# Split-precision key and query projections in the attention layer's rounds, with the row staging buffer moved into the layer output buffer

A Trainium2 kernel in raw Bass, reviewed for correctness before it was run.

## The reference

~~~python
import numpy as np
import jax
import jax.numpy as jnp
def _softmax(x, axis=-1):
    return jax.nn.softmax(x, axis=axis)
def _gelu(x):
    return jax.nn.gelu(x, approximate=True)
def _silu(x):
    return jax.nn.silu(x)
def _sigmoid(x):
    return jax.nn.sigmoid(x)
def _layernorm(x, axis=-1, eps=1e-05):
    m = jnp.mean(x, axis=axis, keepdims=True)
    v = jnp.var(x, axis=axis, keepdims=True)
    return (x - m) / jnp.sqrt(v + eps)
def _scatter_add(tgt, idx, src, axis=0):
    return tgt.at[idx].add(src)
def _segment_sum(src, seg, n):
    return jax.ops.segment_sum(src, seg, n)
kernel_name = 'mk_adj_preln_d2_adj_r2_7d0e90'
def setup_inputs(seed: int=0):
    np.random.seed(seed)
    _w = jnp.asarray
    def _rec_inputs():
        import jax
        import jax.numpy as jnp
        _gk = jax.random.key(seed)
        x = 7.22e-05 + 1 * jax.random.normal(jax.random.fold_in(_gk, 1), (16, 512, 128), jnp.float32)
        _a = jax.random.bernoulli(jax.random.fold_in(_gk, 2), 0.03125, (512, 512))
        _a = jnp.logical_or(_a, jnp.swapaxes(_a, -1, -2))
        _a = jnp.logical_or(_a, jnp.eye(512, dtype=bool))
        _af = _a.astype(jnp.float32)
        _af = _af * jax.random.uniform(jax.random.fold_in(_gk, 3), (512, 512), jnp.float32, 0.05, 0.000976562)
        adj = _af
        return (x, adj)
    x, adj = _rec_inputs()
    def _L0_gnn_setup():
        import jax, jax.numpy as jnp
        import numpy as np
        N_STEPS = 8
        SPATIAL_SCALE = 1.0
        key = jax.random.key(seed)
        ks = jax.random.split(key, 6)
        B, N, D = (32, 512, 128)
        x = jax.random.normal(ks[0], (B, N, D), dtype=jnp.float32)
        adj_mx = jax.random.uniform(ks[1], (N, N), dtype=jnp.float32) / N
        alpha_train = jnp.ones((N,), dtype=jnp.float32)
        w = jnp.eye(D, dtype=jnp.float32) + 0.01 * jax.random.normal(ks[2], (D, D), dtype=jnp.float32)
        d = jax.random.uniform(ks[3], (D,), dtype=jnp.float32)
        fc_in_w = jax.random.normal(ks[4], (D, D), dtype=jnp.float32) * (1.0 / np.sqrt(D))
        fc_in_b = jnp.zeros((D,), dtype=jnp.float32)
        return {'x': x, 'adj_mx': adj_mx, 'alpha_train': alpha_train, 'w': w, 'd': d, 'fc_in_w': fc_in_w, 'fc_in_b': fc_in_b, 'vt': 0}
    _L0_gnn_all = _L0_gnn_setup()
    _L0_gnn_in = {k: v for k, v in _L0_gnn_all.items() if k in ('alpha_train', 'w', 'd', 'fc_in_w', 'fc_in_b')}
    del _L0_gnn_all
    def _L1_gnn_setup():
        import jax, jax.numpy as jnp
        import numpy as np
        EPS_LN = 1e-05
        def _layernorm(x, g, b):
            mu = x.mean(-1, keepdims=True)
            var = ((x - mu) ** 2).mean(-1, keepdims=True)
            return (x - mu) / jnp.sqrt(var + EPS_LN) * g + b
        key = jax.random.key(seed)
        B, N, D, H = (4, 1024, 128, 4)
        hid = int(D * 2.0)
        ks = jax.random.split(key, 12)
        x = jax.random.normal(ks[0], (B, N, D), jnp.float32)
        Au = jax.random.uniform(ks[1], (N, N)) < 0.004
        A = jnp.logical_or(Au, Au.T)
        A = A.at[jnp.arange(N), jnp.arange(N)].set(False)
        Af = A.astype(jnp.float32)
        deg = Af.sum(axis=1)
        L = jnp.diag(deg) - Af
        adjacency = Af + jnp.eye(N, dtype=jnp.float32)
        s = lambda k, sh, f: jax.random.normal(k, sh, jnp.float32) * f
        sc = 1.0 / np.sqrt(D)
        Wc = s(ks[2], (D, D), sc)
        bc = jnp.zeros((D,), jnp.float32)
        Wq = s(ks[3], (D, D), sc)
        Wk = s(ks[4], (D, D), sc)
        Wv = s(ks[5], (D, D), sc)
        Wo = s(ks[6], (D, D), sc)
        bo = jnp.zeros((D,), jnp.float32)
        W1 = s(ks[7], (D, hid), sc)
        b1 = jnp.zeros((hid,), jnp.float32)
        W2 = s(ks[8], (hid, D), 1.0 / np.sqrt(hid))
        b2 = jnp.zeros((D,), jnp.float32)
        g1 = jnp.ones((D,), jnp.float32)
        be1 = jnp.zeros((D,), jnp.float32)
        g2 = jnp.ones((D,), jnp.float32)
        be2 = jnp.zeros((D,), jnp.float32)
        g3 = jnp.ones((D,), jnp.float32)
        be3 = jnp.zeros((D,), jnp.float32)
        return dict(x=x, L=L, adjacency=adjacency, Wc=Wc, bc=bc, g1=g1, be1=be1, Wq=Wq, Wk=Wk, Wv=Wv, Wo=Wo, bo=bo, g2=g2, be2=be2, W1=W1, b1=b1, W2=W2, b2=b2, g3=g3, be3=be3)
    _L1_gnn_all = _L1_gnn_setup()
    _L1_gnn_in = {k: v for k, v in _L1_gnn_all.items() if k in ('Wc', 'bc', 'g1', 'be1', 'Wq', 'Wk', 'Wv', 'Wo', 'bo', 'g2', 'be2', 'W1', 'b1', 'W2', 'b2', 'g3', 'be3')}
    del _L1_gnn_all
    return {'x': x, 'adj': adj, 'L0_gnn_alpha_train': _L0_gnn_in['alpha_train'], 'L0_gnn_w': _L0_gnn_in['w'], 'L0_gnn_d': _L0_gnn_in['d'], 'L0_gnn_fc_in_w': _L0_gnn_in['fc_in_w'], 'L0_gnn_fc_in_b': _L0_gnn_in['fc_in_b'], 'L1_gnn_Wc': _L1_gnn_in['Wc'], 'L1_gnn_bc': _L1_gnn_in['bc'], 'L1_gnn_g1': _L1_gnn_in['g1'], 'L1_gnn_be1': _L1_gnn_in['be1'], 'L1_gnn_Wq': _L1_gnn_in['Wq'], 'L1_gnn_Wk': _L1_gnn_in['Wk'], 'L1_gnn_Wv': _L1_gnn_in['Wv'], 'L1_gnn_Wo': _L1_gnn_in['Wo'], 'L1_gnn_bo': _L1_gnn_in['bo'], 'L1_gnn_g2': _L1_gnn_in['g2'], 'L1_gnn_be2': _L1_gnn_in['be2'], 'L1_gnn_W1': _L1_gnn_in['W1'], 'L1_gnn_b1': _L1_gnn_in['b1'], 'L1_gnn_W2': _L1_gnn_in['W2'], 'L1_gnn_b2': _L1_gnn_in['b2'], 'L1_gnn_g3': _L1_gnn_in['g3'], 'L1_gnn_be3': _L1_gnn_in['be3']}
def reference(x, adj, L0_gnn_alpha_train, L0_gnn_w, L0_gnn_d, L0_gnn_fc_in_w, L0_gnn_fc_in_b, L1_gnn_Wc, L1_gnn_bc, L1_gnn_g1, L1_gnn_be1, L1_gnn_Wq, L1_gnn_Wk, L1_gnn_Wv, L1_gnn_Wo, L1_gnn_bo, L1_gnn_g2, L1_gnn_be2, L1_gnn_W1, L1_gnn_b1, L1_gnn_W2, L1_gnn_b2, L1_gnn_g3, L1_gnn_be3):
    import jax
    import jax.numpy as jnp
    def _L0_gnn_ref(x, adj_mx, alpha_train, w, d, fc_in_w, fc_in_b, vt):
        import jax, jax.numpy as jnp
        import numpy as np
        N_STEPS = 8
        SPATIAL_SCALE = 1.0
        x0 = jax.lax.stop_gradient(x)
        h = jnp.einsum('bnd,ed->bne', x, fc_in_w) + fc_in_b
        alph = jax.nn.sigmoid(alpha_train)[:, None]
        d_clamped = jnp.clip(d, 0.0, 1.0)
        w_eff = w * d_clamped @ w.T
        dt = jnp.float32(SPATIAL_SCALE / N_STEPS)
        def euler_step(h, _):
            ax = jnp.einsum('nm,bmd->bnd', adj_mx, h)
            f = alph * 0.5 * (ax - h) + h @ w_eff - h + x0
            return (h + dt * f, None)
        h, _ = jax.lax.scan(euler_step, h, None, length=N_STEPS)
        return h
    def _L1_gnn_ref(x, L, adjacency, Wc, bc, g1, be1, Wq, Wk, Wv, Wo, bo, g2, be2, W1, b1, W2, b2, g3, be3):
        import jax, jax.numpy as jnp
        import numpy as np
        EPS_LN = 1e-05
        def _layernorm(x, g, b):
            mu = x.mean(-1, keepdims=True)
            var = ((x - mu) ** 2).mean(-1, keepdims=True)
            return (x - mu) / jnp.sqrt(var + EPS_LN) * g + b
        B, N, D = x.shape
        H = 4
        hd = D // H
        eig = jnp.linalg.eigvalsh(L)
        lam_max = eig[-1] + 1e-08
        L_norm = 2.0 * L / lam_max - jnp.eye(N, dtype=L.dtype)
        xp = jnp.einsum('mn,bnf->bmf', L_norm, x)
        h = xp @ Wc + bc
        h = _layernorm(h, g1, be1)
        h = jax.nn.relu(h)
        x1 = h + x
        q = (x1 @ Wq).reshape(B, N, H, hd).transpose(0, 2, 1, 3)
        k = (x1 @ Wk).reshape(B, N, H, hd).transpose(0, 2, 1, 3)
        v = (x1 @ Wv).reshape(B, N, H, hd).transpose(0, 2, 1, 3)
        scores = jnp.einsum('bhnd,bhmd->bhnm', q, k) / np.sqrt(hd).astype(np.float32)
        scores = jnp.where(adjacency[None, None] > 0, scores, jnp.float32(-1000000000.0))
        attn = jax.nn.softmax(scores, axis=-1)
        o = jnp.einsum('bhnm,bhmd->bhnd', attn, v)
        o = o.transpose(0, 2, 1, 3).reshape(B, N, D)
        o = o @ Wo + bo
        x2 = _layernorm(x1 + o, g2, be2)
        m = jax.nn.gelu(x2 @ W1 + b1, approximate=False) @ W2 + b2
        return _layernorm(x2 + m, g3, be3)
    h = jnp.maximum(_layernorm(x, axis=-1), 0.0)
    x = x + _L0_gnn_ref(h, adj, L0_gnn_alpha_train, L0_gnn_w, L0_gnn_d, L0_gnn_fc_in_w, L0_gnn_fc_in_b, 0)
    h = jnp.maximum(_layernorm(x, axis=-1), 0.0)
    x = x + _L1_gnn_ref(h, adj, adj, L1_gnn_Wc, L1_gnn_bc, L1_gnn_g1, L1_gnn_be1, L1_gnn_Wq, L1_gnn_Wk, L1_gnn_Wv, L1_gnn_Wo, L1_gnn_bo, L1_gnn_g2, L1_gnn_be2, L1_gnn_W1, L1_gnn_b1, L1_gnn_W2, L1_gnn_b2, L1_gnn_g3, L1_gnn_be3)
    return x
_drawn_inputs = setup_inputs
def setup_inputs(seed=0):
    import zlib
    import numpy as np
    out = dict(_drawn_inputs(seed))
    spreads = {'L0_gnn_alpha_train': (1.0, 0.6),
     'L0_gnn_fc_in_b': (0.0, 0.1),
     'L1_gnn_bc': (0.0, 0.1),
     'L1_gnn_g1': (1.0, 0.2),
     'L1_gnn_be1': (0.0, 0.1),
     'L1_gnn_bo': (0.0, 0.1),
     'L1_gnn_g2': (1.0, 0.2),
     'L1_gnn_be2': (0.0, 0.1),
     'L1_gnn_b1': (0.0, 0.318),
     'L1_gnn_b2': (0.0, 0.1),
     'L1_gnn_g3': (1.0, 0.2),
     'L1_gnn_be3': (0.0, 0.1)}
    factors = {}
    for name, (base, spread) in spreads.items():
        noise = np.random.default_rng([zlib.crc32(name.encode()), seed]).standard_normal(out[name].shape)
        drawn = base * np.exp(spread * noise) if base else spread * noise
        out[name] = jnp.asarray(drawn.astype(out[name].dtype))
    for name, factor in factors.items():
        out[name] = (out[name] * factor).astype(out[name].dtype)
    return out
~~~

## The kernel before

This version passed the check below.

Parts that the change does not touch are left out, as marked.

~~~python
from contextlib import ExitStack
from math import comb
import concourse.bass as bass
from concourse import mybir
F32 = mybir.dt.float32
F32R = mybir.dt.float32r
BF16 = mybir.dt.bfloat16
ALU = mybir.AluOpType
ACT = mybir.ActivationFunctionType
AX = mybir.AxisListType
BATCH, N, D = 16, 512, 128
P = 128
NT = N // P
STEPS = 8
DT = 1.0 / STEPS
HEADS = 4
HD = D // HEADS
HID = 2 * D
HT = HID // P
EPS = 1e-5
GROUP = 3
MASKED = 1e30
TINY = 1e-15
BC, G1, BE1, BO, G2, BE2, B2, G3, BE3 = range(9)
ROWS = 9
UNITS = NT * HEADS
# ... lines 27 to 46 left out
PAIRS = BATCH // 2
ROW_PLACES = ("T1a", "T2a", "C0a", "C1a", "T1b", "T2b", "C0b", "C2b")
SQUARES = (ROW_PLACES,) * 5 + (ROW_PLACES[:NT],)
TRACES = (("T0a", "C3a"),) * 5 + (("T0a",),)
LAST_SQUARED = len(SQUARES) - 1
SQUARINGS = sum(len(rows) for rows in SQUARES) // NT
LAM_PAIR, KEY_PAIR = LAST_SQUARED + 1, LAST_SQUARED + 2
SHIFT = 0.45
SHIFTED = range(1, SQUARINGS - 4)
assert KEY_PAIR == PAIRS - 1 and 2.0 ** (SQUARINGS - len(SHIFTED)) * (2 / (1 - SHIFT)) ** len(SHIFTED) >= 2.0 ** 16
def scale_steps(q):
    return 6 + NT if q in SHIFTED else 3
def scales_until(q):
    return sum(scale_steps(i) for i in range(q))
class Shared:
    pass
def two_layers(nc, x, adj, alpha, w, d, fc_w, fc_b, Wc, bc, g1, be1, Wq, Wk, Wv, Wo, bo, g2, be2, W1, b1, W2, b2,
# ... lines 64 to 66 left out
    with ExitStack() as whole:
        def tensor(ctx, name, shape, dt=F32):
            return ctx.enter_context(nc.sbuf_tensor(name, shape, dt))
        def sem(name):
            return whole.enter_context(nc.semaphore(name))
        psum = [whole.enter_context(nc.psum_tensor(f"bank{i}", [P, N], F32)) for i in range(8)]
        waited = (sem("dve_waited"), sem("pool_waited"))
        y = tensor(whole, "y", [P, BATCH * N])
        with ExitStack() as early:
            adjT = tensor(early, "adjT", [P, NT, N])
        L_lo = tensor(whole, "L_lo", [P, NT, N], F32R)
        mask = tensor(whole, "mask", [P, NT, N], BF16)
        ident = tensor(whole, "ident", [P, P])
        ones = tensor(whole, "ones", [P, P])
        exponent = tensor(whole, "exponent", [P, NT])
        two_over_lam = tensor(whole, "two_over_lam", [P, 1])
        one = Shared()
        one.row_in = tensor(whole, "row_in", [1, ROWS, D])
        one.bc_all = tensor(whole, "bc_all", [P, ROWS, D])
        one.Wcs = tensor(whole, "W_c", [P, D])
        one.Wqs = tensor(whole, "W_q", [P, D])
        one.Wks = tensor(whole, "W_k", [P, D])
        one.Wvs = tensor(whole, "W_v", [P, D])
        one.Wos = tensor(whole, "W_o", [P, D])
        one.W1s = tensor(whole, "W1s", [P, HID])
        one.W2s = tensor(whole, "W2s", [P, HT, D])
        one.b1s = tensor(whole, "b1s", [P, HT])
        one.stats = tensor(whole, "stats_a", [P, NT, 6])
        one.mv = tensor(whole, "mv_a", [P, NT, 2])
        one.var_eps = tensor(whole, "ve_a", [P, NT])
        one.rstd = [tensor(whole, f"rstd_a{i}", [P, NT]) for i in range(2)]
        one.minus_one = tensor(whole, "minus_one", [P, NT])
        one.mean_rstd = tensor(whole, "mean_rstd_a", [P, NT])
        one.shift = [tensor(whole, f"shift_a{i}", [P, NT]) for i in range(2)]
        one.h = [tensor(whole, f"h{i}", [P, NT, D]) for i in range(2)]
        one.y, one.Lnorm, one.ident, one.exponent = y, adjT, ident, exponent
        one.dve_waited, one.pool_waited = waited
        one.L_lo = L_lo
        one.b_stats, one.b_mv = tensor(whole, "stats_b", [P, NT, 6]), tensor(whole, "mv_b", [P, NT, 2])
        one.b_var_eps, one.b_rstd = tensor(whole, "ve_b", [P, NT]), tensor(whole, "rstd_b", [P, NT])
        one.v = [tensor(whole, "v_0", [P, NT, D]), None]
        with ExitStack() as early:
            one.S = tensor(early, "S", [P, NT, N])
            one.Sq = [tensor(early, f"Sq{i}", [P, NT, N], F32R) for i in range(2)]
            one.B = tensor(early, "B", [P, GROUP, GROUP, D])
            one.powers = tensor(early, "powers", [P, STEPS + 1, D + 1])
            one.U_rows = tensor(early, "U_rows", [GROUP, N])
            one.w_in, one.fc_in, one.wT, one.dwT = (tensor(early, n, [P, D]) for n in ("w_in", "fc_in", "wT", "dwT"))
        one.q_parts, one.k_parts = (tensor(whole, n, [P, 2, N], F32R) for n in ("q_parts", "k_parts"))
        one.q_stack, one.k_stack = [None, None], [None, None]
        one.q_stack[0], one.k_stack[0] = (tensor(whole, f"{n}_stack0", [P, HEADS, N], F32R) for n in "qk")
# ... lines 118 to 122 left out
        one.bounce = [[nc.dram_tensor(f"bounce_{n}{i}", (2, P, N), F32, kind="Internal").ap() for i in range(2)]
                      for n in "qk"]
        one.rows_loaded = sem("rows_loaded")
        one.weights_loaded = sem("weights_loaded")
        one.mlp_loaded = sem("mlp_loaded")
        one.rows_spread = sem("rows_spread")
# ... lines 129 to 174 left out
def flat(t):
    return t[:, :, :].rearrange("p t d -> p (t d)")
def products(left, right):
    (left_hi, left_lo), (right_hi, right_lo) = left, right
    return (left_hi, right_hi), (left_hi, right_lo), (left_lo, right_hi)
# ... lines 180 to 184 left out
def conv_out(act, one, bank, b):
    act.wait_ge(one.conv_psum, b + 1)
    act.activation(one.convT[:, :], bank[:, :], ACT.Copy).then_inc(one.conv_ready, 1)
def conv_weights(pe, one, bank, b):
    pe.wait_ge(one.conv_ready, b + 1)
# ... lines 190 to 193 left out
def z_out(dve, one, bank, b):
    dve.wait_ge(one.z_psum, b + 1)
    at_least(dve, one.z_std_ready, b)
    dve.tensor_tensor(out=one.z[:, :, :], in0=bank[:, :].rearrange("p (t d) -> p t d", d=D),
                      in1=all_tiles(one, BC), op=ALU.add).then_inc(one.z_ready, 1)
def moments(dve, b, source, stats, stats_sem, mv, mv_sem, used_sem, used, dve_waited):
    at_least(dve, mv_sem, b)
    for t in range(NT):
# ... lines 202 to 212 left out
def z_moments(dve, one, b):
    dve.wait_ge(one.z_ready, b + 1)
    moments(dve, b, lambda t: one.z[:, t, :], one.b_stats, one.b_stats_ready, one.b_mv, one.b_mv_ready,
            one.z_std_ready, b, one.dve_waited)
def standardise(dve, out, source, mv, rstd, done):
    for t in range(NT):
        last = dve.tensor_scalar(out[:, t, :], source[:, t, :], mv[:, t, 0:1], rstd[:, t:t + 1],
# ... lines 220 to 242 left out
def x1_transpose(pe, one, bank, b, s):
    pe.wait_ge(one.x1_ready, b + 1)
    for t in range(NT):
        last = pe.transpose(bank[:, t * P:(t + 1) * P], one.x1[s][:, t, :], one.ident[:, :])
    last.then_inc(one.x1T_psum, 1)
def x1T_out(act, one, bank, b):
    act.wait_ge(one.x1T_psum, b + 1)
    at_least(act, one.v_psum, b)
    act.activation(one.x1T[:, :], bank[:, :], ACT.Copy).then_inc(one.x1T_ready, 1)
def k_product(pe, one, bank, b):
    pe.wait_ge(one.x1T_ready, b + 1)
    pe.matmul(bank[:, :], one.Wks[:, :], one.x1T[:, :], start=True, stop=True).then_inc(one.k_psum, 1)
def q_product(pe, one, bank, b):
    pe.matmul(bank[:, :], one.Wqs[:, :], one.x1T[:, :], start=True, stop=True).then_inc(one.q_psum, 1)
def v_product(pe, one, bank, b):
    for t in range(NT):
# ... lines 259 to 261 left out
def k_hi_out(act, one, bank, b, s, half):
    act.wait_ge(one.k_psum, b + 1)
    if not (isinstance(b, int) and b == 0):
        act.wait_ge(one.k_written[1 - s], 16 * (half + s))
    act.activation(one.k_parts[:, 0, :], bank[:, :], ACT.Copy).then_inc(one.k_hi_ready, 1)
def q_hi_out(act, one, bank, b, s, half):
    act.wait_ge(one.q_psum, b + 1)
    if not (isinstance(b, int) and b == 0):
        act.wait_ge(one.q_written[1 - s], 16 * (half + s))
    act.activation(one.q_parts[:, 0, :], bank[:, :], ACT.Copy, scale=-float(HD) ** -0.5).then_inc(one.q_hi_ready, 1)
def k_lo_out(dve, one, bank, b):
    dve.wait_ge(one.k_hi_ready, b + 1)
    dve.tensor_tensor(out=one.k_parts[:, 1, :], in0=bank[:, :], in1=one.k_parts[:, 0, :].bitcast(F32),
                      op=ALU.subtract).then_inc(one.k_lo_ready, 1)
def q_lo_out(dve, one, bank, b):
    dve.wait_ge(one.q_hi_ready, b + 1)
    dve.scalar_tensor_tensor(out=one.q_parts[:, 1, :], in0=bank[:, :], scalar=-float(HD) ** -0.5,
                             in1=one.q_parts[:, 0, :].bitcast(F32), op0=ALU.mult,
                             op1=ALU.subtract).then_inc(one.q_lo_ready, 1)
def v_out(act, one, bank, b, s):
    act.wait_ge(one.v_psum, b + 1)
    act.activation(flat(one.v[s]), bank[:, :], ACT.Copy).then_inc(one.v_copied, 1)
def stack(sp, one, b, s, half):
    both = ((one.k_stack, one.k_lo_ready, one.k_parts, one.k_written, (0, 1, 0, 1)),
# ... lines 286 to 296 left out
def layer0(nc, whole, tensor, sem, psum, x_dram, adj, alpha, w, d, fc_w, fc_b, rows, weights, mlp, one,
           y, adjT, mask, ident, ones, exponent, two_over_lam, waited):
    dve_waited, pool_waited = waited
    with ExitStack() as ctx:
# ... lines 301 to 313 left out
        W = powers[:, 1, 0:D]
        B = one.B
        B_parts = [sb(f"B_{part}", [P, GROUP, GROUP, D], F32R) for part in ("hi", "lo")]
        U = sb("U", [P, NT, GROUP])
# ... lines 318 to 411 left out
        SQ_BANK = psum[7]
# ... lines 413 to 421 left out
        with nc.Block() as block:
            @block.sync
            def _(sp):
# ... lines 425 to 427 left out
                def load_layer1_weights():
# ... lines 429 to 431 left out
                    for tile, source in zip((one.Wcs, one.Wqs, one.Wks, one.Wvs, one.Wos), weights):
                        sp.dma_start(tile[:, :], source).then_inc(one.weights_loaded, 16)
                    W1, W2, b1 = mlp
                    sp.dma_start(one.W1s[:, :], W1).then_inc(one.mlp_loaded, 16)
# ... lines 436 to 508 left out
            def _(pe):
# ... lines 510 to 522 left out
                def power(k):
                    pe.wait_ge(power_ready, k)
                    pe.matmul(psum[5][:, 0:D + 1], W, powers[:, k - 1, :], start=True,
                              stop=True).then_inc(power_psum, 1)
                def node_power(mt, parts, psum_sem):
                    for k in range(NT):
                        for n, (left, right) in enumerate(products(Pn_parts, parts)):
# ... lines 530 to 566 left out
                pe.wait_ge(B_step, STEPS + 1)
                pe.wait_ge(one.rows_loaded, 16 * ROWS)
                row_flat = one.row_in[:, :, :].rearrange("o r d -> o (r d)")
                for c in range(3):
# ... lines 571 to 649 left out
                def early(p, place):
# ... lines 651 to 662 left out
                    if step == (0, "Y0_1"):
                        pe.wait_ge(one.weights_loaded, 16 * 5)
                        pe.wait_ge(lam_step, 6 + NT)
                        for k in range(NT):
# ... lines 667 to 738 left out
            def _(act):
# ... lines 740 to 746 left out
                for mt in range(NT):
                    act.wait_ge(adjT_psum, mt + 1)
                    act.activation(adjT[:, mt, :], psum[mt][:, :], ACT.Copy).then_inc(adjT_ready, 1)
                for mt in range(NT):
                    act.wait_ge(P_ready, NT + mt + 1)
                    act.activation(Pn_parts[0][:, mt, :], Pn[:, mt, :], ACT.Copy).then_inc(Pn_hi_ready, 1)
                for mt in range(NT):
                    act.wait_ge(PT_psum, mt + 1)
                    act.activation(PT_parts[0][:, mt, :], psum[mt][:, :], ACT.Copy).then_inc(PT_hi_ready, 1)
                def enter(b, s):
                    act.wait_ge(ln_pool, 4 * b + 4)
# ... lines 758 to 764 left out
                    act.wait_ge(x0_ready, b + 1)
                    act.activation(x0_parts[0][:, :, :], x0[:, :, :], ACT.Copy).then_inc(x0_hi_ready, 1)
                for mt in range(NT):
                    if mt == NT - 1:
                        enter(0, 0)
                    act.wait_ge(P2_psum, mt + 1)
                    act.activation(P2T_parts[0][:, mt, :], psum[mt][:, :], ACT.Copy).then_inc(PT_hi_ready, 1)
                act.wait_ge(B_step, STEPS + 1 + n_B)
                act.activation(B_parts[0][:, :, :, :], B[:, :, :, :], ACT.Copy).then_inc(B_hi_ready, 1)
                for mt in range(NT):
                    act.wait_ge(P3_psum, mt + 1)
                    act.activation(P3T_parts[0][:, mt, :], psum[mt][:, :], ACT.Copy).then_inc(PT_hi_ready, 1)
                def T_hi(m, b):
                    act.wait_ge(T_psum[m], b + 1)
                    act.activation(T_parts[m][0], psum[4 + m][:, :], ACT.Copy).then_inc(T_hi_ready[m], 1)
                def square_out(p, place):
                    squaring = squaring_at(p, place)
# ... lines 782 to 788 left out
                def C2_hi(b, s):
                    act.wait_ge(C_ready, NT * (b + 1))
                    at_least(act, Y0_psum, b - s)
                    act.activation(pair_parts[0][:, :, s, :], C2[:, :, :], ACT.Copy).then_inc(C2_hi_ready, 1)
                def Y1_hi(p, half):
                    if half == 0:
                        act.wait_ge(Y1_psum, 2 * p)
                    act.wait_ge(Y1_ready, 2 * p - 1 + half)
                    act.activation(pair_parts[0][:, 2 * half:2 * half + 2, :, :], C1[:, 2 * half:2 * half + 2, :, :],
                                   ACT.Copy).then_inc(Y1_hi_ready, 1)
                def pair(p):
                    a, b = 2 * p, 2 * p + 1
# ... lines 801 to 856 left out
            def _(dve):
                def power_out(k):
# ... lines 859 to 861 left out
                    else:
                        dve.tensor_copy(powers[:, k, :], psum[5][:, 0:D + 1]).then_inc(power_ready, 1)
                def turned_lo(mt, parts, count):
                    dve.wait_ge(PT_hi_ready, count)
                    dve.tensor_tensor(out=parts[1][:, mt, :], in0=psum[mt][:, :],
                                      in1=parts[0][:, mt, :].bitcast(F32), op=ALU.subtract).then_inc(PT_lo_ready, 1)
                dve.wait_ge(setup_psum, turned_small)
                dve.tensor_copy(small[:, :], psum[6][:, 0:NT + 2]).then_inc(dve_setup, 1)
# ... lines 870 to 1006 left out
                def Y1_lo(p, half):
                    dve.wait_ge(Y1_hi_ready, 2 * p - 1 + half)
                    dve.tensor_tensor(out=pair_parts[1][:, 2 * half:2 * half + 2, :, :],
                                      in0=C1[:, 2 * half:2 * half + 2, :, :],
                                      in1=pair_parts[0][:, 2 * half:2 * half + 2, :, :].bitcast(F32),
                                      op=ALU.subtract).then_inc(Y1_lo_ready, 1)
                def y_out(p, half):
                    dve.wait_ge(Y0_psum, 2 * p - 1 + half)
# ... lines 1015 to 1018 left out
                def early(p, at):
# ... lines 1020 to 1032 left out
                    if step == (0, "lam"):
# ... lines 1034 to 1049 left out
                        for t in range(NT):
                            own = adjT[:, t, t * P:(t + 1) * P]
                            dve.tensor_tensor(out=own, in0=own, in1=ident[:, :], op=ALU.subtract).then_inc(lam_step, 1)
                    if step == (0, "z0"):
                        z_out(dve, one, SQ_BANK, 0)
# ... lines 1055 to 1185 left out
                    for nt in range(NT):
                        dve.wait_ge(bias_psum, nt + 1)
                        dve.tensor_copy(bias[:, nt, :, :].rearrange("p i d -> p (i d)"), psum[nt][:, 0:GROUP * D]
                                        ).then_inc(bias_ready, 1)
                x0_lo(0)
                for mt in range(NT):
                    turned_lo(mt, P3T_parts, 2 * NT + mt + 1)
                dve.wait_ge(B_hi_ready, 1)
                dve.tensor_tensor(out=B_parts[1][:, :, :, :], in0=B[:, :, :, :],
                                  in1=B_parts[0][:, :, :, :].bitcast(F32), op=ALU.subtract).then_inc(B_lo_ready, 1)
                for p in range(PAIRS + 1):
                    pair(p)
AT_X1, AT_X1T, AT_X1T_OUT, AT_K, AT_Q, AT_K_HI, AT_Q_HI, AT_K_LO, AT_Q_LO = 1, 2, 2, 3, 4, 3, 4, 4, 5
AT_V, AT_V_OUT = 14, 14
AT_CONV, AT_CONV_OUT, AT_Z, AT_Z_OUT, AT_Z_MOMENTS, AT_Z_STD = 6, 9, 10, 11, 12, 14
AT_Y_MOMENTS, AT_H = 9, (11, 12, 13)
AT_RINV, AT_SPREAD, AT_SPREAD_OUT, AT_O, AT_PROJ, AT_Z2 = 0, 3, 4, 8, 11, 12
AT_Z2_MOMENTS, AT_Z2_STD = 3, 5
TURN_LAG = 3
VALUES_LAG = 7
VALUES_STEP = 2
DVE_COPIES = (0, 7, 11, 13, 15)
AT_TRANSPOSE, AT_PRODUCTS = ((BATCH, 6), (BATCH, 9)), ((BATCH + 1, 2), (BATCH + 1, 5))
AT_W1_HI, AT_X2T_HI = (BATCH, 4), ((BATCH, 7), (BATCH, 10), (BATCH + 1, 3), (BATCH + 1, 6))
AT_HIDDEN = ((BATCH + 1, 2), (BATCH + 1, 5))
# ... lines 1211 to 1213 left out
AT_L_HI, AT_L_LO = (1, 1), (1, 2)
RING = 4
TURNED = 8
STACKS = 4
def copied(by_dve, batch, unit):
    mine = [u for u in range(UNITS) if (u in DVE_COPIES) == by_dve]
    return len(mine) * batch + sum(u <= unit for u in mine)
def layer1(nc, whole, tensor, sem, psum, one, out_dram, y, mask, ident, exponent, waited):
    dve_waited, pool_waited = waited
    x2 = tensor(whole, "x2", [P, BATCH * N])
    bc_all = one.bc_all
    Wos, W1s, W2s, b1s = one.Wos, one.W1s, one.W2s, one.b1s
    x2T = tuple((t[:, 0, :], t[:, 1, :]) for t in (one.q_parts, one.k_parts))
    W1_parts = tuple(one.q_stack[0][:, part, 0:HID] for part in range(2))
    gelu = ((flat(one.h[0]), flat(one.h[1])), (flat(one.z_gain), flat(one.z_norm)))
    W1_hi_ready, W1_lo_ready, x2T_psum, x2T_hi_ready, x2T_lo_ready, hid_psum, gelu_ready, mlp_psum, z3_ready = (
# ... lines 1230 to 1291 left out
    def transposed_hi(act, b):
        act.wait_ge(x2T_psum, b + 1)
        if b < 2:
            act.wait_ge((one.q_written[1], one.k_written[1])[b], 16 * (BATCH // 2))
        act.activation(x2T[b % 2][0], x2_bank(b)[:, :], ACT.Copy).then_inc(x2T_hi_ready, 1)
    def transposed_lo(dve, b):
        dve.wait_ge(x2T_hi_ready, b + 1)
        dve.tensor_tensor(out=x2T[b % 2][1], in0=x2_bank(b)[:, :], in1=x2T[b % 2][0].bitcast(F32),
                          op=ALU.subtract).then_inc(x2T_lo_ready, 1)
    def hidden_activations(act, b):
        if b == 0:
# ... lines 1303 to 1354 left out
    def split_b2(dve):
# ... lines 1356 to 1360 left out
        dve.tensor_tensor(out=b2_rest[0], in0=row, in1=b2_hi[:, :, :].bitcast(F32),
                          op=ALU.subtract).then_inc(b2_step, 1)
        dve.wait_ge(b2_step, 3)
        dve.tensor_scalar(b2_rest[1], b2_rest[0], ident[0:2, 1:2], None, ALU.mult).then_inc(b2_step, 1)
        dve.wait_ge(b2_step, 4)
        dve.scalar_tensor_tensor(out=b2_parts[:, :, :], in0=b2_hi[:, :, :].bitcast(F32), scalar=ident[0:2, 0:1],
                                 in1=b2_rest[1], op0=ALU.mult, op1=ALU.add).then_inc(b2_step, 1)
    with ExitStack() as ctx:
        def sb(name, shape, dt=F32):
            return tensor(ctx, name, shape, dt)
        stats_c, mv_c = sb("stats_c", [P, NT, 6]), sb("mv_c", [P, NT, 2])
        ve_c, rstd_c = sb("ve_c", [P, NT]), sb("rstd_c", [P, NT])
        z2_std = sb("z2_std", [P, NT, D])
        one.x1[1], one.v[1] = sb("x1_1", [P, NT, D]), sb("v_1", [P, NT, D])
        x1 = one.x1
        x1_bo = [sb(f"x1_bo{i}", [P, NT, D]) for i in range(2)]
        one.q_stack[1], one.k_stack[1] = (sb(f"{n}_stack1", [P, HEADS, N], F32R) for n in "qk")
        q_stack, k_stack, v = one.q_stack, one.k_stack, one.v
        prob = [sb(f"prob{i}", [P, N]) for i in range(RING)]
        low = sb("low", [P, TURNED])
        probT = [sb(f"probT{i}", [P, NT, P]) for i in range(TURNED)]
        row_sums = [sb(f"row_sums{i}", [P, UNITS]) for i in range(2)]
        sums_inv = sb("sums_inv", [P, UNITS])
        rinv = sb("rinv", [P, UNITS * HD])
        spread = sb("spread", [P, N])
        oT = sb("oT", [P, N])
        z2 = sb("z2", [P, NT, D])
        z2_gain = sb("z2_gain", [P, NT, D])
        L_parts = (sb("L_hi", [P, NT, N], F32R), one.L_lo)
        h_parts = tuple(sb(f"h_{part}", [P, NT, D], F32R) for part in ("hi", "lo"))
        L_hi_ready, L_lo_ready, h_hi_ready, h_lo_ready = (
            sem(n) for n in ("L_hi_ready", "L_lo_ready", "h_hi_ready", "h_lo_ready"))
        z2_std_ready, z2_gain_ready, sums_inv_ready = (
            sem(n) for n in ("z2_std_ready", "z2_gain_ready", "sums_inv_ready"))
        x1_ready, x1_bo_ready, x1T_ready, q_lo_ready, k_lo_ready, v_copied, stacked = (
            one.x1_ready, one.x1_bo_ready, one.x1T_ready, one.q_lo_ready, one.k_lo_ready, one.v_copied, one.stacked)
        scores_psum, masked, exp_done, turned_psum = (
            sem(n) for n in ("scores_psum", "masked", "exp_done", "turned_psum"))
        copied_act, copied_dve = sem("copied_act"), sem("copied_dve")
        o_psum, rinv_ready, spread_psum, spread_ready, oT_ready = (
            sem(n) for n in ("o_psum", "rinv_ready", "spread_psum", "spread_ready", "oT_ready"))
        proj_psum, z2_ready, c_stats, c_mv, c_pool, x2_ready = (
            sem(n) for n in ("proj_psum", "z2_ready", "c_stats", "c_mv", "c_pool", "x2_ready"))
# ... lines 1404 to 1414 left out
        A_BANK, B_BANK = psum[4], psum[5]
        STACK_DMAS = 2 * STACKS * 16
        def parts(r):
            return within(r, 0, BATCH - 1), within(r, 1, BATCH), within(r, 2, BATCH + 1)
        def spread_bank(r):
            return B_BANK if r <= BATCH else psum[1]
        def proj_bank(e):
            return B_BANK if e < BATCH - 1 else psum[7]
        def copy_wait(eng, batch, unit):
            by_dve = unit in DVE_COPIES
            at_least(eng, copied_dve if by_dve else copied_act, copied(by_dve, batch, unit))
        with nc.Block() as block:
# ... lines 1427 to 1436 left out
            def _(pool):
# ... lines 1438 to 1457 left out
                def round_(r, s, half):
                    enters, attends, leaves = parts(r)
                    if leaves:
                        spread_inverses(r - 2)
# ... lines 1462 to 1469 left out
                        pool.wait_ge(z2_gain_ready, e + 1)
                        pool.tensor_tensor(out=x2[:, bass.ds(e * N, N)].rearrange("p (t d) -> p t d", d=D),
                                           in0=z2_gain[:, :, :], in1=all_tiles(one, BE2), op=ALU.add
                                           ).then_inc(x2_ready, 1)
                    if within(r, 0, BATCH - 3):
                        h_scales(pool, one, r + 2, s)
                    if enters:
                        add_bo(r, s)
                    if within(r, 0, BATCH - 2):
                        z_root(pool, one, r + 1)
                    if within(r, 0, BATCH - 2):
                        norm_z(pool, one, r + 1)
                add_bo(0, 0)
                unrolled(round_, BATCH + 2, first=1)
                scales_3(pool, 0)
                round_(BATCH + 2, 0, BATCH // 2 + 1)
                for b in range(1, BATCH):
                    scales_3(pool, b)
            @block.tensor
            def _(pe):
                def scores(a, s, u, half):
                    if u == 0:
                        pe.wait_ge(stacked[s], STACK_DMAS * half)
                    at_least(pe, masked, UNITS * a + u - 1)
                    t, head = divmod(u, HEADS)
                    pe.matmul(psum[u % 2][:, :], q_stack[s][:, head, t * P:(t + 1) * P], k_stack[s][:, head, :],
                              start=True, stop=True).then_inc(scores_psum, 1)
                def turn(batch, u):
                    pe.wait_ge(exp_done, UNITS * batch + u + 1)
                    if isinstance(batch, int) and batch == 0 and u < 2:
                        pass
                    elif u < 2:
                        copy_wait(pe, batch - 1, u - 2 + UNITS)
                    else:
                        copy_wait(pe, batch, u - 2)
                    for mt in range(NT):
                        last = pe.transpose(psum[2 + u % 2][:, mt * P:(mt + 1) * P],
                                            prob[u % RING][:, mt * P:(mt + 1) * P], ident[:, :])
                    last.then_inc(turned_psum, 1)
                def values(batch, s, t, first):
# ... lines 1510 to 1527 left out
                def round_(r, s, half):
                    enters, attends, leaves = parts(r)
                    a, e = r - 1, r - 2
                    for u in range(UNITS):
# ... lines 1532 to 1537 left out
                        if u + 1 == UNITS and enters:
                            scores(r, s, 0, half + 1)
                        if u == AT_X1T and enters:
                            x1_transpose(pe, one, A_BANK, r, s)
                        if u == AT_SPREAD and leaves:
                            pe.wait_ge(rinv_ready, e + 1)
                            pe.wait_ge(v_copied, min(r, BATCH))
                            bank = spread_bank(r)
                            for t in range(NT):
                                last = pe.transpose(bank[:, t * P:(t + 1) * P], rinv[:, t * P:(t + 1) * P],
                                                    ident[:, :])
                            last.then_inc(spread_psum, 1)
                        if u == AT_K and enters:
                            at_least(pe, oT_ready, r - 2)
                            k_product(pe, one, psum[7 - s], r)
                        if u == AT_Q and enters:
                            q_product(pe, one, A_BANK, r)
                        if AT_CONV <= u < AT_CONV + NT and within(r, 0, BATCH - 2):
                            if u == AT_CONV:
                                pe.wait_ge(q_lo_ready, r + 1)
                                pe.wait_ge(h_lo_ready, r)
                                pe.wait_ge(L_lo_ready, 1)
                            k = u - AT_CONV
                            for n, (h_part, L_part) in enumerate(products(h_parts, L_parts)):
                                last = pe.matmul(A_BANK[:, :], h_part[:, k, :], L_part[:, k, :],
                                                 start=k == 0 and n == 0, stop=k == NT - 1 and n == 2)
                            if k == NT - 1:
                                last.then_inc(one.conv_psum, 1)
                        if u == AT_PROJ and leaves:
# ... lines 1567 to 1571 left out
                        if u == AT_Z and within(r, 0, BATCH - 2):
                            conv_weights(pe, one, A_BANK, r + 1)
                        if u == AT_V and enters:
                            at_least(pe, z2_ready, r - 1)
# ... lines 1576 to 1590 left out
            def _(act):
                def copy_turned(batch, u):
                    act.wait_ge(turned_psum, UNITS * batch + u + 1)
                    act.activation(probT[u % TURNED][:, :, :].rearrange("p t n -> p (t n)"), psum[2 + u % 2][:, :],
                                   ACT.Copy).then_inc(copied_act, 1)
                def round_(r, s, half):
                    enters, attends, leaves = parts(r)
                    a, e = r - 1, r - 2
                    for u in range(UNITS):
# ... lines 1600 to 1603 left out
                            act.activation(prob[u % RING][:, :], prob[u % RING][:, :], ACT.Exp,
                                           bias=low[:, u % TURNED:u % TURNED + 1], scale=-1.0,
                                           accum_out=row_sums[1 - s][:, u:u + 1]).then_inc(exp_done, 1)
                        if (r, u) == AT_L_HI:
                            act.activation(L_parts[0][:, :, :], one.Lnorm[:, :, :], ACT.Copy).then_inc(L_hi_ready, 1)
                        x = (u - TURN_LAG) % UNITS
                        if x not in DVE_COPIES:
                            if u < TURN_LAG and leaves:
                                copy_turned(e, x)
                            if u >= TURN_LAG and attends:
                                copy_turned(a, x)
                        if u == AT_X1T_OUT and enters:
                            x1T_out(act, one, A_BANK, r)
                        if u == AT_K_HI and enters:
                            k_hi_out(act, one, psum[7 - s], r, s, half)
                        if u == AT_Q_HI and enters:
                            q_hi_out(act, one, A_BANK, r, s, half)
                        if u in AT_H and within(r, 0, BATCH - 3):
                            normalise(act, one, r + 2, s, AT_H.index(u))
                        if u == 0 and within(r, 2, BATCH - 2):
                            normalise(act, one, r + 1, 1 - s, NT - 1)
                        if u == AT_V_OUT and enters:
                            v_out(act, one, B_BANK, r, s)
                        if u == AT_SPREAD_OUT and leaves:
                            act.wait_ge(spread_psum, e + 1)
                            at_least(act, oT_ready, e)
                            act.activation(spread[:, :], spread_bank(r)[:, :], ACT.Copy).then_inc(spread_ready, 1)
                        if u == AT_CONV_OUT and within(r, 0, BATCH - 2):
                            conv_out(act, one, A_BANK, r + 1)
                        if (r, u) == AT_W1_HI:
                            act.wait_ge(one.mlp_loaded, 16 * 3)
                            act.wait_ge(scores_psum, UNITS * (BATCH - 1))
                            act.activation(W1_parts[0], W1s[:, :], ACT.Copy).then_inc(W1_hi_ready, 1)
                        if (r, u) in AT_HIDDEN:
                            hidden_activations(act, AT_HIDDEN.index((r, u)))
# ... lines 1639 to 1648 left out
            def _(dve):
# ... lines 1650 to 1653 left out
                def round_(r, s, half):
                    enters, attends, leaves = parts(r)
                    a, e = r - 1, r - 2
                    finishes = within(r, 3, BATCH + 2)
                    for u in range(UNITS):
# ... lines 1659 to 1665 left out
                        if (r, u) == AT_L_LO:
                            dve.wait_ge(L_hi_ready, 1)
                            dve.tensor_tensor(out=L_parts[1][:, :, :], in0=one.Lnorm[:, :, :],
                                              in1=L_parts[0][:, :, :].bitcast(F32), op=ALU.subtract).then_inc(L_lo_ready, 1)
                        x = (u - TURN_LAG) % UNITS
                        if x in DVE_COPIES:
                            if u < TURN_LAG and leaves:
                                copy_turned(e, x)
                            if u >= TURN_LAG and attends:
                                copy_turned(a, x)
                        if u == AT_X1 and enters:
                            residual(dve, one, r, s)
                        if u == AT_Y_MOMENTS and within(r, 0, BATCH - 3):
                            y_moments(dve, one, r + 2)
                        if u == AT_RINV and leaves:
                            dve.wait_ge(exp_done, UNITS * (e + 1))
                            at_least(dve, rinv_ready, e)
                            dve.reciprocal(sums_inv[:, :], row_sums[s][:, :]).then_inc(sums_inv_ready, 1)
                        if u == AT_K_LO and enters:
                            k_lo_out(dve, one, psum[7 - s], r)
                        if u == AT_Q_LO and enters:
                            q_lo_out(dve, one, A_BANK, r)
                        if u == AT_O and leaves:
                            dve.wait_ge(o_psum, NT * (e + 1))
                            dve.wait_ge(spread_ready, e + 1)
                            at_least(dve, proj_psum, e)
                            dve.tensor_tensor(out=oT[:, :], in0=psum[6 + s][:, :], in1=spread[:, :],
                                              op=ALU.mult).then_inc(oT_ready, 1)
                        if u == AT_Z_OUT and within(r, 0, BATCH - 2):
                            z_out(dve, one, A_BANK, r + 1)
                        if u == AT_Z2 and leaves:
                            dve.wait_ge(proj_psum, e + 1)
# ... lines 1698 to 1714 left out
                        if (r, u) == AT_W1_LO:
                            dve.wait_ge(W1_hi_ready, 1)
                            dve.tensor_tensor(out=W1_parts[1], in0=W1s[:, :], in1=W1_parts[0].bitcast(F32),
                                              op=ALU.subtract).then_inc(W1_lo_ready, 1)
                        if (r, u) == AT_SPLIT_B2:
                            split_b2(dve)
# ... lines 1721 to 1732 left out
_INS = ["x", "adj", "L0_gnn_alpha_train", "L0_gnn_w", "L0_gnn_d", "L0_gnn_fc_in_w", "L0_gnn_fc_in_b",
# ... lines 1734 to 1736 left out
def kernel(**inputs):
# ... lines 1738 to 1743 left out
    for name in _INS:
        a = _np.ascontiguousarray(inputs[name])
        arrays[f"in_{name}_dram"] = a
        args.append(nc.dram_tensor(f"in_{name}_dram", a.shape, _mybir.dt.from_np(a.dtype), kind="ExternalInput").ap())
    args.append(nc.dram_tensor("out_dram", (BATCH, N, D), _mybir.dt.float32, kind="ExternalOutput").ap())
# ... lines 1749 to 1751 left out
~~~

## The change

In the second layer's round loop, the key and query projections change from one full fp32 matmul each to three float32r matmuls over high and low parts. GpSimd splits `Wks` and `Wqs` once, and ScalarE and VectorE split the transposed `x1` every round into `q_parts`, which is idle until the query itself is written there. The full-precision `x1T` copy is kept for the value projection. To make room for the weight parts, the one-partition `row_in` staging tile becomes a slice of `y`, in columns that the first layer fills late.

~~~diff
--- before.py
+++ after.py
@@ -80,9 +80,8 @@
         ones = tensor(whole, "ones", [P, P])
         exponent = tensor(whole, "exponent", [P, NT])
         two_over_lam = tensor(whole, "two_over_lam", [P, 1])
         one = Shared()
-        one.row_in = tensor(whole, "row_in", [1, ROWS, D])
         one.bc_all = tensor(whole, "bc_all", [P, ROWS, D])
         one.Wcs = tensor(whole, "W_c", [P, D])
         one.Wqs = tensor(whole, "W_q", [P, D])
         one.Wks = tensor(whole, "W_k", [P, D])
@@ -98,8 +97,9 @@
         one.minus_one = tensor(whole, "minus_one", [P, NT])
         one.mean_rstd = tensor(whole, "mean_rstd_a", [P, NT])
         one.shift = [tensor(whole, f"shift_a{i}", [P, NT]) for i in range(2)]
         one.h = [tensor(whole, f"h{i}", [P, NT, D]) for i in range(2)]
+        one.row_in = y[0:1, 12 * N:12 * N + ROWS * D].rearrange("o (r d) -> o r d", d=D)
         one.y, one.Lnorm, one.ident, one.exponent = y, adjT, ident, exponent
         one.dve_waited, one.pool_waited = waited
         one.L_lo = L_lo
         one.b_stats, one.b_mv = tensor(whole, "stats_b", [P, NT, 6]), tensor(whole, "mv_b", [P, NT, 2])
@@ -1194,9 +1194,9 @@
                 dve.tensor_tensor(out=B_parts[1][:, :, :, :], in0=B[:, :, :, :],
                                   in1=B_parts[0][:, :, :, :].bitcast(F32), op=ALU.subtract).then_inc(B_lo_ready, 1)
                 for p in range(PAIRS + 1):
                     pair(p)
-AT_X1, AT_X1T, AT_X1T_OUT, AT_K, AT_Q, AT_K_HI, AT_Q_HI, AT_K_LO, AT_Q_LO = 1, 2, 2, 3, 4, 3, 4, 4, 5
+AT_X1, AT_X1T, AT_X1T_OUT, AT_X1T_LO, AT_K, AT_Q, AT_K_HI, AT_Q_HI, AT_K_LO, AT_Q_LO = 1, 2, 2, 2, 3, 4, 3, 4, 4, 5
 AT_V, AT_V_OUT = 14, 14
 AT_CONV, AT_CONV_OUT, AT_Z, AT_Z_OUT, AT_Z_MOMENTS, AT_Z_STD = 6, 9, 10, 11, 12, 14
 AT_Y_MOMENTS, AT_H = 9, (11, 12, 13)
 AT_RINV, AT_SPREAD, AT_SPREAD_OUT, AT_O, AT_PROJ, AT_Z2 = 0, 3, 4, 8, 11, 12
@@ -1370,8 +1370,10 @@
             return tensor(ctx, name, shape, dt)
         stats_c, mv_c = sb("stats_c", [P, NT, 6]), sb("mv_c", [P, NT, 2])
         ve_c, rstd_c = sb("ve_c", [P, NT]), sb("rstd_c", [P, NT])
         z2_std = sb("z2_std", [P, NT, D])
+        x1T_parts = tuple(one.q_parts[:, part, :] for part in range(2))
+        Wk_parts, Wq_parts = (tuple(sb(f"{n}_{part}", [P, D], F32R) for part in ("hi", "lo")) for n in ("W_k", "W_q"))
         one.x1[1], one.v[1] = sb("x1_1", [P, NT, D]), sb("v_1", [P, NT, D])
         x1 = one.x1
         x1_bo = [sb(f"x1_bo{i}", [P, NT, D]) for i in range(2)]
         one.q_stack[1], one.k_stack[1] = (sb(f"{n}_stack1", [P, HEADS, N], F32R) for n in "qk")
@@ -1387,8 +1389,9 @@
         z2 = sb("z2", [P, NT, D])
         z2_gain = sb("z2_gain", [P, NT, D])
         L_parts = (sb("L_hi", [P, NT, N], F32R), one.L_lo)
         h_parts = tuple(sb(f"h_{part}", [P, NT, D], F32R) for part in ("hi", "lo"))
+        x1T_hi_ready, x1T_lo_ready, W_split = sem("x1T_hi_ready"), sem("x1T_lo_ready"), sem("W_split")
         L_hi_ready, L_lo_ready, h_hi_ready, h_lo_ready = (
             sem(n) for n in ("L_hi_ready", "L_lo_ready", "h_hi_ready", "h_lo_ready"))
         z2_std_ready, z2_gain_ready, sums_inv_ready = (
             sem(n) for n in ("z2_std_ready", "z2_gain_ready", "sums_inv_ready"))
@@ -1478,8 +1481,14 @@
                     if within(r, 0, BATCH - 2):
                         z_root(pool, one, r + 1)
                     if within(r, 0, BATCH - 2):
                         norm_z(pool, one, r + 1)
+                pool.wait_ge(one.weights_loaded, 16 * 5)
+                for n, (source, (hi, lo)) in enumerate(((one.Wks, Wk_parts), (one.Wqs, Wq_parts))):
+                    pool.tensor_copy(hi[:, :], source[:, :]).then_inc(W_split, 1)
+                    pool.wait_ge(W_split, 2 * n + 1)
+                    pool.tensor_tensor(out=lo[:, :], in0=source[:, :], in1=hi[:, :].bitcast(F32),
+                                       op=ALU.subtract).then_inc(W_split, 1)
                 add_bo(0, 0)
                 unrolled(round_, BATCH + 2, first=1)
                 scales_3(pool, 0)
                 round_(BATCH + 2, 0, BATCH // 2 + 1)
@@ -1493,8 +1502,12 @@
                     at_least(pe, masked, UNITS * a + u - 1)
                     t, head = divmod(u, HEADS)
                     pe.matmul(psum[u % 2][:, :], q_stack[s][:, head, t * P:(t + 1) * P], k_stack[s][:, head, :],
                               start=True, stop=True).then_inc(scores_psum, 1)
+                def split_product(pe, bank, parts):
+                    for n, (w, x) in enumerate(products(parts, x1T_parts)):
+                        last = pe.matmul(bank[:, :], w[:, :], x, start=n == 0, stop=n == 2)
+                    return last
                 def turn(batch, u):
                     pe.wait_ge(exp_done, UNITS * batch + u + 1)
                     if isinstance(batch, int) and batch == 0 and u < 2:
                         pass
@@ -1548,11 +1561,14 @@
                                                     ident[:, :])
                             last.then_inc(spread_psum, 1)
                         if u == AT_K and enters:
                             at_least(pe, oT_ready, r - 2)
-                            k_product(pe, one, psum[7 - s], r)
+                            pe.wait_ge(W_split, 4)
+                            pe.wait_ge(x1T_lo_ready, r)
+                            split_product(pe, psum[7 - s], Wk_parts).then_inc(one.k_psum, 1)
                         if u == AT_Q and enters:
-                            q_product(pe, one, A_BANK, r)
+                            pe.wait_ge(x1T_ready, r + 1)
+                            split_product(pe, A_BANK, Wq_parts).then_inc(one.q_psum, 1)
                         if AT_CONV <= u < AT_CONV + NT and within(r, 0, BATCH - 2):
                             if u == AT_CONV:
                                 pe.wait_ge(q_lo_ready, r + 1)
                                 pe.wait_ge(h_lo_ready, r)
@@ -1612,8 +1628,13 @@
                                 copy_turned(e, x)
                             if u >= TURN_LAG and attends:
                                 copy_turned(a, x)
                         if u == AT_X1T_OUT and enters:
+                            act.wait_ge(one.x1T_psum, r + 1)
+                            act.wait_ge(one.q_written[1 - s], 16 * (half + s))
+                            act.activation(x1T_parts[0], A_BANK[:, :], ACT.Copy).then_inc(x1T_hi_ready, 1)
+                        if u == AT_K_HI and enters:
+                            act.wait_ge(x1T_lo_ready, r)
                             x1T_out(act, one, A_BANK, r)
                         if u == AT_K_HI and enters:
                             k_hi_out(act, one, psum[7 - s], r, s, half)
                         if u == AT_Q_HI and enters:
@@ -1680,8 +1701,13 @@
                         if u == AT_RINV and leaves:
                             dve.wait_ge(exp_done, UNITS * (e + 1))
                             at_least(dve, rinv_ready, e)
                             dve.reciprocal(sums_inv[:, :], row_sums[s][:, :]).then_inc(sums_inv_ready, 1)
+                        if u == AT_X1T_LO and enters:
+                            dve.wait_ge(x1T_hi_ready, r)
+                            dve.tensor_tensor(out=x1T_parts[1], in0=A_BANK[:, :],
+                                              in1=x1T_parts[0].bitcast(F32), op=ALU.subtract
+                                              ).then_inc(x1T_lo_ready, 1)
                         if u == AT_K_LO and enters:
                             k_lo_out(dve, one, psum[7 - s], r)
                         if u == AT_Q_LO and enters:
                             q_lo_out(dve, one, A_BANK, r)
~~~

## The check

The check is the build for the chip, then a run in the instruction-level simulator with its race detector on. The run must end, and the outputs must be finite and agree with the reference within bounds. The ways it can end:

A. it passes
B. a data race: two accesses to the same memory (SBUF, PSUM or DRAM) that nothing orders, a PSUM bank conflict among them
C. a semaphore race: a wait that different increments can meet, or an increment or clear that is not ordered with a wait and can change what the wait sees
D. deadlock or hang: instructions wait on each other for ever, whether the build finds the cycle, the simulator stops, or the run times out
E. NaN or inf turns up in an output or on the way
F. wrong values: finite, but they differ from the reference by more than the check allows
G. a read of memory that was never written or still holds another tile's data, or an access out of bounds
H. the build refuses the kernel: no space, an operand or instruction that the hardware rules do not allow, or a check of the builder such as low-precision accumulation
I. the chip stops the program with an error

## The review, before the run

**`q_parts` reuse, the largest hazard.** It now holds x1T hi/lo and later q hi/lo in the same round.
- The old reader is the previous round's bounce DMA. ScalarE waits `one.q_written[1 - s], 16 * (half + s)` before the hi write, the same wait `q_hi_out` already uses. If `s` and `half` are the round's parity and half, as the waits suggest, r=1 needs `q_written[0]` ≥ 16, r=2 needs `q_written[1]` ≥ 16, and r=3 needs `q_written[0]` ≥ 32. Each matches one DMA per earlier round of that parity.
- VectorE's lo write follows `x1T_hi_ready`, so it inherits that order.
- `q_hi_out` overwrites part 0 only after `q_psum`, which the last of the three query matmuls raises. PE completes in order, so the key matmuls are finished too. `q_lo_out` follows `q_hi_ready`.
- The later `x2T` alias still waits for `16 * (BATCH // 2)`.

**A_BANK.** PE transposes, ScalarE reads hi, VectorE reads for lo, ScalarE reads again in `x1T_out`, then PE writes q. The links are `x1T_psum`, `x1T_hi_ready`, `x1T_lo_ready` and `x1T_ready`. The second ScalarE read waits `x1T_lo_ready, r`, so it cannot collide with VectorE's read; the Trainium skill's PSUM page counts even two simultaneous reads as a collision. The query product now waits `x1T_ready, r + 1` before overwriting. That wait also protects `v_product`, which is later on PE and reads `x1T`.

**psum[7 - s].** The key product keeps `at_least(pe, oT_ready, r - 2)`. Replacing its `x1T_ready` wait loses no needed order, because `x1T_lo_ready` still follows ScalarE's step 2.

**Counts.** `x1T_hi_ready` and `x1T_lo_ready` start in layer 1, whose first round is r=1. One increment per round makes waiting for `r` exact. `x1T_psum` and `x1T_ready` include batch 0 from layer 0, so `r + 1` is right. `W_split` goes 1, 2, 3, 4. The wait for 3 needs all three earlier increments, and PE waits for 4.

**Deadlock.**
- VectorE at step 2 issues its mask and its copy of unit 15 before waiting for ScalarE's hi.
- - ScalarE at step 2 needs PE's transpose of step 2, which needs the residual of step 1.
- PE at step 3 waits for lo.
- ScalarE at step 3 runs `x1T_out` before `k_hi_out`, so PE's query wait at step 4 can be met.
- The stack DMA awaited at step 2 must already have finished for this round's scores. No cycle appears.

**Shapes and build.** `w[:, :]` is [128,128] and the moving operand is [128,512], both F32R, into one fp32 bank, like the existing convolution. Accumulation starts at n=0 and stops at n=2. The constant tuple has ten names and ten values. Four weight parts cost 4×512 = 2048 bytes per partition, and dropping `row_in` returns 4608. The removal shifts later allocations uniformly, so the deliberate overlays keep their relative places. GpSimd writing F32R is new in the visible code; a float32r destination should cast like any other, but this is a small build or rounding risk.

**Numerics.** Hi·hi, hi·lo and lo·hi drop only lo·lo, as in the existing split products.

**Least trusted: `row_in` inside `y`.** It covers partition 0, columns 6144 to 7295, which is batches 12, 13 and a quarter of 14; `y` has 8192 columns. PE waits `16 * ROWS` and reads it in the setup, before the pairs. `y_out` for batch 12 waits a much later `Y0_psum`, so that overwrite is ordered. Merging `(r d)` is contiguous. `split_b2` combines its row with `ident[0:2, ...]`, so it needs two partitions and cannot be reading this one-partition tile. What cannot be closed from the shown lines is another early use of those columns, such as a load of x or a setup overlay. The offset 12·N, three whole [P, NT, N] tiles, looks chosen to clear such overlays.

Chances: A 76%, B 11%, C 1%, D 3%, E 1%, F 3%, G 1%, H 4%, I 0%.

Forecast: A.

## The result

The version passed the check. It also gave the right result on a Trainium2 chip.

## An earlier try

An earlier version of this change read memory that it had not written, or went out of bounds:

~~~text
RuntimeError: Attempt to read data for sbuf tensor B_hi (id: 70) accessed memory that's potentially conflicting with
  - U_rows (line 69, 
~~~

From that version to this one:

~~~diff
--- before.py
+++ after.py
@@ -92,30 +92,30 @@
         one.b1s = tensor(whole, "b1s", [P, HT])
         one.stats = tensor(whole, "stats_a", [P, NT, 6])
         one.mv = tensor(whole, "mv_a", [P, NT, 2])
         one.var_eps = tensor(whole, "ve_a", [P, NT])
         one.rstd = [tensor(whole, f"rstd_a{i}", [P, NT]) for i in range(2)]
         one.minus_one = tensor(whole, "minus_one", [P, NT])
         one.mean_rstd = tensor(whole, "mean_rstd_a", [P, NT])
         one.shift = [tensor(whole, f"shift_a{i}", [P, NT]) for i in range(2)]
         one.h = [tensor(whole, f"h{i}", [P, NT, D]) for i in range(2)]
+        one.row_in = y[0:1, 12 * N:12 * N + ROWS * D].rearrange("o (r d) -> o r d", d=D)
         one.y, one.Lnorm, one.ident, one.exponent = y, adjT, ident, exponent
         one.dve_waited, one.pool_waited = waited
         one.L_lo = L_lo
         one.b_stats, one.b_mv = tensor(whole, "stats_b", [P, NT, 6]), tensor(whole, "mv_b", [P, NT, 2])
         one.b_var_eps, one.b_rstd = tensor(whole, "ve_b", [P, NT]), tensor(whole, "rstd_b", [P, NT])
         one.v = [tensor(whole, "v_0", [P, NT, D]), None]
         with ExitStack() as early:
             one.S = tensor(early, "S", [P, NT, N])
             one.Sq = [tensor(early, f"Sq{i}", [P, NT, N], F32R) for i in range(2)]
             one.B = tensor(early, "B", [P, GROUP, GROUP, D])
             one.powers = tensor(early, "powers", [P, STEPS + 1, D + 1])
-            one.row_in = tensor(early, "row_in", [1, ROWS, D])
             one.U_rows = tensor(early, "U_rows", [GROUP, N])
             one.w_in, one.fc_in, one.wT, one.dwT = (tensor(early, n, [P, D]) for n in ("w_in", "fc_in", "wT", "dwT"))
         one.q_parts, one.k_parts = (tensor(whole, n, [P, 2, N], F32R) for n in ("q_parts", "k_parts"))
         one.q_stack, one.k_stack = [None, None], [None, None]
         one.q_stack[0], one.k_stack[0] = (tensor(whole, f"{n}_stack0", [P, HEADS, N], F32R) for n in "qk")
         one.x1 = [tensor(whole, "x1_0", [P, NT, D]), None]
         one.x1T = tensor(whole, "x1T", [P, N])
         one.convT = tensor(whole, "convT", [P, N])
         one.z, one.z_std, one.z_gain, one.z_norm = (
~~~

## Which parts matter

Each of these was run through the same check:

- the change without its part at lines 1482 to 1482 (from `add_bo(0, 0)`) of the kernel before: deadlocked ("DeadlockException: Deadlock detected! / simulate(): machine quiescent with 6 timeline(s) still parked — deadlock: /   core 0 I-10308: parked on SemWait { wait: SyncWait { sync_type: semaphore, id: 129, ant_name: Some("k_psum"), wait_mode: sem_ge_imm, wait_value: Some(2), wait_reg: None }, receive_overhead_ns: 4 }")
- the change without its part at lines 1497 to 1554 (from `def turn(batch, u):`) of the kernel before: passed the check
- the change without its part at lines 1616 to 1684 (from `x1T_out(act, one, A_BANK, r)`) of the kernel before: deadlocked ("DeadlockException: Deadlock detected! / simulate(): machine quiescent with 28 timeline(s) still parked — deadlock: /   core 0 I-10311: parked on SemWait { wait: SyncWait { sync_type: semaphore, id: 129, ant_name: Some("k_psum"), wait_mode: sem_ge_imm, wait_value: Some(2), wait_reg: None }, receive_overhead_ns: 4 }")

## Why

**Staging place of `row_in`.** This is where the earlier try and the passing version differ. The earlier try put `row_in` inside the `early` stack, between `powers` and `U_rows`, and stopped on a read of `B_hi` "potentially conflicting with" `U_rows`.

`row_in` takes 9 × 128 × 4 = 4608 bytes per partition. The `early` tiles are released and later tiles reuse their space. An entry in the middle of that stack therefore raises `U_rows` and the four tiles after it by 4608 bytes against everything allocated after the release. That `B_hi` then met `U_rows` this way is read from the code, and the message agrees with it.

The passing version allocates nothing for `row_in`. Removing it from `whole` moves every later tile allocated before the layer 1 additions down by the same 4608 bytes, so early and late tiles among these keep their relative places. The four weight parts then add 4 × 512 = 2048 bytes below the layer 1 tiles allocated after them. The slice of `y` is partition 0, columns 6144 to 7295. PE waits `one.rows_loaded, 16 * ROWS` and reads it in setup, before layer 0 writes batches 12 to 14.

**`q_parts` used twice in a round.** ScalarE waits `act.wait_ge(one.q_written[1 - s], 16 * (half + s))` before writing x1T's high part, so the previous batch's bounce DMA has finished reading. VectorE's low part follows `x1T_hi_ready`. `q_hi_out` overwrites part 0 only after `q_psum`, which the last query matmul raises. Dropping the `q_written` wait was not run; most lines of `stack` are left out, so the printed code does not settle whether PE's `stacked` wait for the previous batch's scores would order the same DMA first.

**A_BANK.** The order is transposes, high part, low part, `x1T_out`, query product. `act.wait_ge(x1T_lo_ready, r)` keeps ScalarE's second read behind VectorE's read. `pe.wait_ge(one.x1T_ready, r + 1)` keeps PE from overwriting the bank under that second read, and it also covers `v_product`, later on PE. Losing the `x1T_ready` wait could put two engines on one bank at once (not run).

**Semaphore counts.** `x1T_hi_ready` and `x1T_lo_ready` begin in layer 1 at round 1 and rise once a round, so waiting for `r` is exact. `x1T_ready` also counts batch 0, hence `r + 1`. Waiting for `r + 1` on the new semaphores would ask for an increment from a later round (not run).

**Producers.** Two runs show that both producers are needed.
- PE in round 1 passes `pe.wait_ge(W_split, 4)` and `pe.wait_ge(x1T_lo_ready, r)` before the key product that raises `k_psum`. In ScalarE's code, `k_hi_out` in that round waits for `k_psum` to reach `b + 1` = 2.
- Without the GpSimd loop nothing raises `W_split`. PE never issues the key product, and the run deadlocks with a wait on `k_psum` 2 parked.
- Without the ScalarE and VectorE parts nothing raises `x1T_lo_ready`, and the same wait on `k_psum` is parked.
- The message prints one parked wait of 6 and of 28. PE's own wait is read from the code.

**Numerics.** `products` keeps hi·hi, hi·lo and lo·hi and drops only lo·lo. With the PE part left out, the key and query products stay full fp32, and that version also passed.

**Not settled.** The two passes do not compare the accuracy of the two forms, and no run shows whether the split is faster. Why columns 6144 to 7295 of `y` are free of other early uses lies in lines left out; the passing run only shows that no conflict was found.

## On a chip

The version also gave the right result on a Trainium2 chip, so what stays open is whether that holds from run to run, since the engines' timing there need not match the simulator's. The Trainium skill's page "PSUM — Partial Sum Buffer" says that two engines on one bank and quadrant at once are not arbitrated and return wrong data with an error status, which is what the `x1T_lo_ready` and `x1T_ready` waits on A_BANK prevent. The waits rest on the code; the number of chip runs is not shown.

## The review in hindsight

The forecast was right. The deciding step was following `q_parts` and A_BANK through the round engine by engine, with `q_written` worked out for rounds 1 to 3 and `r` set against `r + 1` by where each semaphore starts. The two deadlocked runs agree with the review's reading that `W_split` and `x1T_lo_ready` gate the key product.

Its sentence "The removal shifts later allocations uniformly, so the deliberate overlays keep their relative places" names the property that separates this version from the earlier try. It also named `row_in` as the place of least trust, and the earlier try did fail over where `row_in` was put.

One weakness lies in the chances. B got 11% and G 1%, and the review does not tie its doubt about overlays to either, while the overlay fault of the earlier try was reported as a read of conflicting memory, case G. The remark that the offset 12·N "looks chosen to clear such overlays" was a guess. The review said openly that the shown lines could not close that question.

## What to carry to other kernels

Where tiles share space through allocation order, work out which tiles move and by how many bytes before adding or moving one: an entry in the middle of a released stack shifts the tiles after it in that stack against every tile allocated after the release, while a slice of an existing buffer shifts none but shares its bytes with that buffer's other uses, each of which has to be traced. When a scratch buffer gets a second use in the same loop trip, follow each old reader to the wait in front of the new write. When new semaphores gate an old product, find the producer of each and count from where it starts, since one missing producer parks the whole chain. A pass with either form of a product says only that both are within the check's bounds.
